# DLRM tower: separate PSUM banks for transposes and one-hot lookups, next tile's transposes spread between the dot units, and dot evacuation shared by VectorE and ScalarE

A Trainium2 kernel in raw Bass, reviewed for correctness before it was run.

## The reference

~~~python
import numpy as np
import jax
import jax.numpy as jnp
def _softmax(x, axis=-1):
    return jax.nn.softmax(x, axis=axis)
def _gelu(x):
    return jax.nn.gelu(x, approximate=True)
def _silu(x):
    return jax.nn.silu(x)
def _sigmoid(x):
    return jax.nn.sigmoid(x)
def _layernorm(x, axis=-1, eps=1e-05):
    m = jnp.mean(x, axis=axis, keepdims=True)
    v = jnp.var(x, axis=axis, keepdims=True)
    return (x - m) / jnp.sqrt(v + eps)
def _scatter_add(tgt, idx, src, axis=0):
    return tgt.at[idx].add(src)
def _segment_sum(src, seg, n):
    return jax.ops.segment_sum(src, seg, n)
kernel_name = 'mk_dlrm_tower_d1_rec_r8_2e50d0'
def setup_inputs(seed: int=0):
    np.random.seed(seed)
    _w = jnp.asarray
    def _rec_inputs():
        import jax
        import jax.numpy as jnp
        _tk = jax.random.key(seed)
        dense_ctx = jax.random.normal(jax.random.fold_in(_tk, 190), (2048, 16), jnp.float32)
        ids = jnp.stack([jax.random.randint(jax.random.fold_in(_tk, 200 + f), (2048,), 0, v, jnp.int32) for f, v in enumerate([1250, 12500, 1000, 1000, 1250, 1250, 1000, 1000, 1000, 125000, 12500, 12500, 1000, 12500, 1250, 12500, 1000, 1250, 1250, 1000, 12500, 1250, 1000, 12500, 1000, 12500, 1000])], axis=1)
        tbl_0 = 0.05 * jax.random.normal(jax.random.fold_in(_tk, 500 + 0), (1250, 128), jnp.float32)
        tbl_1 = 0.05 * jax.random.normal(jax.random.fold_in(_tk, 500 + 1), (12500, 128), jnp.float32)
        tbl_2 = 0.05 * jax.random.normal(jax.random.fold_in(_tk, 500 + 2), (1000, 128), jnp.float32)
        tbl_3 = 0.05 * jax.random.normal(jax.random.fold_in(_tk, 500 + 3), (1000, 128), jnp.float32)
        tbl_4 = 0.05 * jax.random.normal(jax.random.fold_in(_tk, 500 + 4), (1250, 128), jnp.float32)
        tbl_5 = 0.05 * jax.random.normal(jax.random.fold_in(_tk, 500 + 5), (1250, 128), jnp.float32)
        tbl_6 = 0.05 * jax.random.normal(jax.random.fold_in(_tk, 500 + 6), (1000, 128), jnp.float32)
        tbl_7 = 0.05 * jax.random.normal(jax.random.fold_in(_tk, 500 + 7), (1000, 128), jnp.float32)
        tbl_8 = 0.05 * jax.random.normal(jax.random.fold_in(_tk, 500 + 8), (1000, 128), jnp.float32)
        tbl_9 = 0.05 * jax.random.normal(jax.random.fold_in(_tk, 500 + 9), (125000, 128), jnp.float32)
        tbl_10 = 0.05 * jax.random.normal(jax.random.fold_in(_tk, 500 + 10), (12500, 128), jnp.float32)
        tbl_11 = 0.05 * jax.random.normal(jax.random.fold_in(_tk, 500 + 11), (12500, 128), jnp.float32)
        tbl_12 = 0.05 * jax.random.normal(jax.random.fold_in(_tk, 500 + 12), (1000, 128), jnp.float32)
        tbl_13 = 0.05 * jax.random.normal(jax.random.fold_in(_tk, 500 + 13), (12500, 128), jnp.float32)
        tbl_14 = 0.05 * jax.random.normal(jax.random.fold_in(_tk, 500 + 14), (1250, 128), jnp.float32)
        tbl_15 = 0.05 * jax.random.normal(jax.random.fold_in(_tk, 500 + 15), (12500, 128), jnp.float32)
        tbl_16 = 0.05 * jax.random.normal(jax.random.fold_in(_tk, 500 + 16), (1000, 128), jnp.float32)
        tbl_17 = 0.05 * jax.random.normal(jax.random.fold_in(_tk, 500 + 17), (1250, 128), jnp.float32)
        tbl_18 = 0.05 * jax.random.normal(jax.random.fold_in(_tk, 500 + 18), (1250, 128), jnp.float32)
        tbl_19 = 0.05 * jax.random.normal(jax.random.fold_in(_tk, 500 + 19), (1000, 128), jnp.float32)
        tbl_20 = 0.05 * jax.random.normal(jax.random.fold_in(_tk, 500 + 20), (12500, 128), jnp.float32)
        tbl_21 = 0.05 * jax.random.normal(jax.random.fold_in(_tk, 500 + 21), (1250, 128), jnp.float32)
        tbl_22 = 0.05 * jax.random.normal(jax.random.fold_in(_tk, 500 + 22), (1000, 128), jnp.float32)
        tbl_23 = 0.05 * jax.random.normal(jax.random.fold_in(_tk, 500 + 23), (12500, 128), jnp.float32)
        tbl_24 = 0.05 * jax.random.normal(jax.random.fold_in(_tk, 500 + 24), (1000, 128), jnp.float32)
        tbl_25 = 0.05 * jax.random.normal(jax.random.fold_in(_tk, 500 + 25), (12500, 128), jnp.float32)
        tbl_26 = 0.05 * jax.random.normal(jax.random.fold_in(_tk, 500 + 26), (1000, 128), jnp.float32)
        _rk = jax.random.fold_in(_tk, 7)
        W_top1 = 0.0521996 * jax.random.normal(jax.random.fold_in(_tk, 801), (367, 512), jnp.float32)
        W_top2 = 0.0441942 * jax.random.normal(jax.random.fold_in(_tk, 802), (512, 256), jnp.float32)
        W_top3 = 0.0625 * jax.random.normal(jax.random.fold_in(_tk, 803), (256, 1), jnp.float32)
        b_top1 = jnp.zeros((512,), jnp.float32)
        b_top2 = jnp.zeros((256,), jnp.float32)
        return (dense_ctx, ids, tbl_0, tbl_1, tbl_2, tbl_3, tbl_4, tbl_5, tbl_6, tbl_7, tbl_8, tbl_9, tbl_10, tbl_11, tbl_12, tbl_13, tbl_14, tbl_15, tbl_16, tbl_17, tbl_18, tbl_19, tbl_20, tbl_21, tbl_22, tbl_23, tbl_24, tbl_25, tbl_26, W_top1, b_top1, W_top2, b_top2, W_top3)
    dense_ctx, ids, tbl_0, tbl_1, tbl_2, tbl_3, tbl_4, tbl_5, tbl_6, tbl_7, tbl_8, tbl_9, tbl_10, tbl_11, tbl_12, tbl_13, tbl_14, tbl_15, tbl_16, tbl_17, tbl_18, tbl_19, tbl_20, tbl_21, tbl_22, tbl_23, tbl_24, tbl_25, tbl_26, W_top1, b_top1, W_top2, b_top2, W_top3 = _rec_inputs()
    def _L0_rec_setup():
        import jax, jax.numpy as jnp
        import numpy as np
        def _tri_indices(num_feas):
            return np.array([i * num_feas + j for j in range(1, num_feas) for i in range(j)], dtype=np.int32)
        key = jax.random.key(seed)
        batch, num_feas, embed_dim = (2048, 27, 128)
        inputs = jax.random.normal(key, (batch, num_feas, embed_dim), dtype=jnp.float32)
        return {'inputs': inputs, 'num_feas': num_feas}
    _L0_rec_all = _L0_rec_setup()
    _L0_rec_in = {k: v for k, v in _L0_rec_all.items() if k in ()}
    del _L0_rec_all
    return {'dense_ctx': dense_ctx, 'ids': ids, 'tbl_0': tbl_0, 'tbl_1': tbl_1, 'tbl_2': tbl_2, 'tbl_3': tbl_3, 'tbl_4': tbl_4, 'tbl_5': tbl_5, 'tbl_6': tbl_6, 'tbl_7': tbl_7, 'tbl_8': tbl_8, 'tbl_9': tbl_9, 'tbl_10': tbl_10, 'tbl_11': tbl_11, 'tbl_12': tbl_12, 'tbl_13': tbl_13, 'tbl_14': tbl_14, 'tbl_15': tbl_15, 'tbl_16': tbl_16, 'tbl_17': tbl_17, 'tbl_18': tbl_18, 'tbl_19': tbl_19, 'tbl_20': tbl_20, 'tbl_21': tbl_21, 'tbl_22': tbl_22, 'tbl_23': tbl_23, 'tbl_24': tbl_24, 'tbl_25': tbl_25, 'tbl_26': tbl_26, 'W_top1': W_top1, 'b_top1': b_top1, 'W_top2': W_top2, 'b_top2': b_top2, 'W_top3': W_top3}
def reference(dense_ctx, ids, tbl_0, tbl_1, tbl_2, tbl_3, tbl_4, tbl_5, tbl_6, tbl_7, tbl_8, tbl_9, tbl_10, tbl_11, tbl_12, tbl_13, tbl_14, tbl_15, tbl_16, tbl_17, tbl_18, tbl_19, tbl_20, tbl_21, tbl_22, tbl_23, tbl_24, tbl_25, tbl_26, W_top1, b_top1, W_top2, b_top2, W_top3):
    import jax
    import jax.numpy as jnp
    def _L0_rec_ref(inputs, num_feas):
        import jax, jax.numpy as jnp
        import numpy as np
        def _tri_indices(num_feas):
            return np.array([i * num_feas + j for j in range(1, num_feas) for i in range(j)], dtype=np.int32)
        dot = jnp.einsum('bnd,bmd->bnm', inputs, inputs)
        idx = jnp.asarray(_tri_indices(num_feas))
        flat = dot.reshape(inputs.shape[0], num_feas * num_feas)
        return flat[:, idx]
    e = jnp.stack([tbl_0[ids[:, 0]], tbl_1[ids[:, 1]], tbl_2[ids[:, 2]], tbl_3[ids[:, 3]], tbl_4[ids[:, 4]], tbl_5[ids[:, 5]], tbl_6[ids[:, 6]], tbl_7[ids[:, 7]], tbl_8[ids[:, 8]], tbl_9[ids[:, 9]], tbl_10[ids[:, 10]], tbl_11[ids[:, 11]], tbl_12[ids[:, 12]], tbl_13[ids[:, 13]], tbl_14[ids[:, 14]], tbl_15[ids[:, 15]], tbl_16[ids[:, 16]], tbl_17[ids[:, 17]], tbl_18[ids[:, 18]], tbl_19[ids[:, 19]], tbl_20[ids[:, 20]], tbl_21[ids[:, 21]], tbl_22[ids[:, 22]], tbl_23[ids[:, 23]], tbl_24[ids[:, 24]], tbl_25[ids[:, 25]], tbl_26[ids[:, 26]]], axis=1)
    z = _L0_rec_ref(e, 27)
    z = z.reshape(z.shape[0], -1)
    h = jnp.concatenate([z, dense_ctx], axis=1)
    h = jnp.maximum(h @ W_top1 + b_top1, 0.0)
    h = jnp.maximum(h @ W_top2 + b_top2, 0.0)
    y = h @ W_top3
    return y
_drawn_inputs = setup_inputs
def setup_inputs(seed=0):
    import zlib
    import numpy as np
    out = dict(_drawn_inputs(seed))
    spreads = {'b_top1': (0.0, 0.1), 'b_top2': (0.0, 0.1)}
    factors = {}
    for name, (base, spread) in spreads.items():
        noise = np.random.default_rng([zlib.crc32(name.encode()), seed]).standard_normal(out[name].shape)
        drawn = base * np.exp(spread * noise) if base else spread * noise
        out[name] = jnp.asarray(drawn.astype(out[name].dtype))
    for name, factor in factors.items():
        out[name] = (out[name] * factor).astype(out[name].dtype)
    return out
~~~

## The kernel before

This version passed the check below.

~~~python
import concourse.bass as bass
from concourse import mybir
from contextlib import ExitStack
P = 128
BATCH, D = 2048, 128
FEATURES = 27
DENSE = 16
SIZES = [1250, 12500, 1000, 1000, 1250, 1250, 1000, 1000, 1000, 125000, 12500, 12500, 1000, 12500, 1250,
         12500, 1000, 1250, 1250, 1000, 12500, 1250, 1000, 12500, 1000, 12500, 1000]
ONEHOT = [2, 3, 6, 7, 8, 12, 16, 19]
GATHERED = [f for f in range(FEATURES) if f not in ONEHOT]
SLOTS = GATHERED + ONEHOT
NG, NO = len(GATHERED), len(ONEHOT)
BLK = 256
BLOCKS = BATCH // BLK
TILES = BLK // P
QUAD = 4
NQ = BLK // QUAD
PAD = P // QUAD
VOCAB = 1000
CHUNKS = 8
VP = VOCAB // CHUNKS
HALF = CHUNKS // 2
GROUPS = [range(a, min(a + 4, NG)) for a in range(0, NG, 4)]
NGR = len(GROUPS)
PAIRS_OH = NO // 2
LEAD_UNITS = PAIRS_OH
BLOCK_UNITS = TILES * NGR + PAIRS_OH
QUADS_BANK = 4
UNIT_BANKS = 2
UNIT_Q = QUADS_BANK * UNIT_BANKS
UNITS = NQ // UNIT_Q
UNITS_TILE = UNITS // TILES
SQ = FEATURES * FEATURES
H1, H2 = 512, 256
M1, M2 = H1 // P, H2 // P
MLP_STEPS = M1 + M2 + 1
STRIDE = FEATURES + 1
KMAX = 13
I_CHUNKS = [(0, 9), (9, 18), (18, 26)]
DENSE_HALF = DENSE // 2
DENSE_AT = 9 * KMAX
FAR_AT = 8 * KMAX
K_ROWS = [DENSE_AT + DENSE_HALF, DENSE_AT + DENSE_HALF, FAR_AT + 13]
def onehot_unit(v):
    return NGR + v if v < 2 else 2 * NGR + v
def tile_unit(q, last):
    return q * (NGR + (0 if last else 2))
def build(nc, ids_gather, ids_onehot, dense, tables, w1, b1, w2, b2, w3, y):
    f32, f32r, i32 = mybir.dt.float32, mybir.dt.float32r, mybir.dt.int32
    ALU = mybir.AluOpType
    ACT = mybir.ActivationFunctionType
    dots_dram = nc.dram_tensor("dots_dram", (BLOCKS, SQ, QUAD, NQ), f32).ap()
    with ExitStack() as ctx:
        def sb(name, shape, dt):
            return ctx.enter_context(nc.sbuf_tensor(name, shape, dt))
        def pb(name, shape):
            return ctx.enter_context(nc.psum_tensor(name, shape, f32))
        def sem(name):
            return ctx.enter_context(nc.semaphore(name))
        tab_hi = sb("tab_hi", [P, NO, CHUNKS, D], f32r)
        tab_lo = sb("tab_lo", [P, NO, CHUNKS, D], f32r)
        emb = sb("emb", [P, 2, BLK, PAD], f32)
        rows = sb("rows", [P, TILES, NG, D], f32)
        idx = sb("idx", [P, 2 * TILES, NG], i32)
        idb = sb("idb", [P, 4, BLK], i32)
        mask = sb("mask", [P, 2, HALF, BLK], f32r)
        dots = sb("dots", [P, 2, FEATURES, NQ], f32)
        zT = sb("zT", [P, 2, 3, BLK], f32)
        w1_sb = sb("w1_sb", [P, 3, H1], f32)
        w2_sb = sb("w2_sb", [P, M1, H2], f32)
        w3_sb = sb("w3_sb", [P, M2], f32)
        b1_sb = sb("b1_sb", [P, M1], f32)
        b2_sb = sb("b2_sb", [P, M2], f32)
        h1 = sb("h1", [P, M1, BLK], f32)
        h2 = sb("h2", [P, M2, BLK], f32)
        y_sb = sb("y_sb", [1, 2, BLK], f32)
        ident = sb("ident", [P, P], f32)
        cmp_i = sb("cmp_i", [P, CHUNKS], i32)
        cmp = sb("cmp", [P, CHUNKS], f32)
        staged = emb[0:VP, 1, :, :].rearrange("p a s -> p (a s)").rearrange(
            "p (f n) -> p f n", f=NO)
        emb_ps = pb("emb_ps", [P, 2, 512])
        dots_ps = pb("dots_ps", [P, 2, UNIT_BANKS, 512])
        mlp_ps = pb("mlp_ps", [P, 2, 512])
        table_in = [sem(f"table_in{f}") for f in range(NO)]
        idx_in = [sem(f"idx_in{k}") for k in range(2 * TILES)]
        idb_in = [sem(f"idb_in{k}") for k in range(4)]
        weights_in = sem("weights_in")
        gathered = [[sem(f"gathered{q}_{g}") for g in range(NGR)] for q in range(TILES)]
        ident_zeroed = sem("ident_zeroed")
        ident_ready = sem("ident_ready")
        cmp_iota = sem("cmp_iota")
        cmp_ready = sem("cmp_ready")
        hi_ready = sem("hi_ready")
        lo_ready = sem("lo_ready")
        pads_zero = sem("pads_zero")
        mask_ready = sem("mask_ready")
        mask_used = sem("mask_used")
        tile_full = sem("tile_full")
        emb_ps_empty = sem("emb_ps_empty")
        dots_ps_full = sem("dots_ps_full")
        dots_ps_empty = sem("dots_ps_empty")
        mlp_ps_full = sem("mlp_ps_full")
        mlp_ps_empty = sem("mlp_ps_empty")
        dots_out = [sem(f"dots_out{k}") for k in range(2)]
        z_in = [sem(f"z_in{k}") for k in range(2)]
        MLP_CREDIT, DOTS_CREDIT, Y_CREDIT = MLP_STEPS, 1, 2
        dots_stored = sem("dots_stored")
        y_stored = sem("y_stored")
        y_out = [sem(f"y_out{k}") for k in range(2)]
        block = ctx.enter_context(nc.Block())
        def unit0(b):
            return LEAD_UNITS + BLOCK_UNITS * b
        def run_blocks(engine, step):
            step(0, 0, 0)
            with engine.Fori(0, BLOCKS // 2 - 1) as pair:
                step(2 * pair + 1, 1, pair)
                step(2 * pair + 2, 0, pair + 1)
            step(BLOCKS - 1, 1, BLOCKS // 2 - 1)
        def is_int(x, v):
            return isinstance(x, int) and x == v
        @block.sync
        def _(sp):
            sp.sem_inc(dots_stored, DOTS_CREDIT)
            sp.sem_inc(y_stored, Y_CREDIT)
            def load_idx(b, parity, nth):
                for q in range(TILES):
                    k = parity * TILES + q
                    sp.dma_start(idx[:, k, :], ids_gather[:, bass.ds((b * TILES + q) * NG, NG)]
                                 ).then_inc(idx_in[k], 16)
            def load_idb(b, f):
                sp.dma_start(idb[:, f % 4, :],
                             ids_onehot[f:f + 1, bass.ds(b * BLK, BLK)].broadcast_to([P, BLK])
                             ).then_inc(idb_in[f % 4], 16)
            def store_y(b, parity):
                sp.wait_ge(mlp_ps_empty, MLP_CREDIT + MLP_STEPS * (b + 1))
                sp.dma_start(y[0:1, bass.ds(b * BLK, BLK)], y_sb[0:1, parity, :]).then_inc(y_out[parity], 16)
            load_idx(0, 0, 0)
            for f in range(4):
                load_idb(0, f)
            for f in range(NO):
                for a, z in ((0, 112), (112, VP)):
                    sp.dma_start(staged[a:z, f, :],
                                 tables[ONEHOT[f]].rearrange("(p c) d -> p (c d)", c=CHUNKS)[a:z, :]
                                 ).then_inc(table_in[f], 16)
            row = 0
            for c in range(3):
                sp.dma_start(w1_sb[0:K_ROWS[c], c, :], w1[row:row + K_ROWS[c], :]).then_inc(weights_in, 16)
                row += K_ROWS[c]
            sp.dma_start(w2_sb[:, :, :], w2.rearrange("(m p) n -> p m n", p=P)).then_inc(weights_in, 16)
            sp.dma_start(w3_sb[:, :], w3).then_inc(weights_in, 16)
            sp.dma_start(b1_sb[:, :], b1).then_inc(weights_in, 16)
            sp.dma_start(b2_sb[:, :], b2).then_inc(weights_in, 16)
            for f in range(4, NO + 4):
                sp.wait_ge(mask_ready, 2 * (f - 4) + 2)
                load_idb(f // NO, f % NO)
            def step(b, parity, nth):
                last = is_int(b, BLOCKS - 1)
                if not last:
                    if not is_int(b, 0):
                        sp.wait_ge(tile_full, TILES * NGR * b)
                    load_idx(b + 1, 1 - parity, nth)
                    for f in range(4, NO + 4):
                        sp.wait_ge(mask_ready, 2 * (NO * (b + 1) + f - 4) + 2)
                        load_idb(b + 1 + f // NO, f % NO)
                if not is_int(b, 0):
                    store_y(b - 1, 1 - parity)
                sp.wait_ge(dots_ps_empty, UNITS * b + UNITS)
                square = dots_dram[bass.ds(b, 1), :, :, :].rearrange(
                    "o (i j) s g -> (o i) j s g", j=FEATURES)
                for s in range(QUAD):
                    sp.dma_start(square[:, :, s, :], dots[PAD * s:PAD * s + FEATURES, parity, :, :]
                                 ).then_inc(dots_out[parity], 16)
                if not is_int(b, 0):
                    sp.wait_ge(mlp_ps_empty, MLP_STEPS * b)
                sp.wait_ge(dots_out[parity], 16 * QUAD * (nth + 1))
                sp.sem_inc(dots_stored, 1)
                if not is_int(b, 0):
                    sp.wait_ge(y_out[1 - parity], 16 * (nth + (1 if parity == 1 else 0)))
                    sp.sem_inc(y_stored, 1)
                flat = dots_dram[bass.ds(b, 1), 0:STRIDE * 26, :, :].rearrange(
                    "o (i c) s g -> (o i) c (s g)", c=STRIDE)
                for c, (a, z) in enumerate(I_CHUNKS):
                    sp.dma_start(zT[0:(z - a) * KMAX, parity, c, :], flat[a:z, 1:KMAX + 1, :]
                                 ).then_inc(z_in[parity], 16)
                sp.dma_start(zT[FAR_AT:FAR_AT + 13, parity, 2, :], flat[0:13, KMAX + 1, :]
                             ).then_inc(z_in[parity], 16)
                for c in range(2):
                    sp.dma_start(zT[DENSE_AT:DENSE_AT + DENSE_HALF, parity, c, :],
                                 dense[c * DENSE_HALF:(c + 1) * DENSE_HALF, bass.ds(b * BLK, BLK)]
                                 ).then_inc(z_in[parity], 16)
            run_blocks(sp, step)
            store_y(BLOCKS - 1, 1)
            for k in range(2):
                sp.wait_ge(y_out[k], 16 * (BLOCKS // 2))
            for k in range(4):
                sp.wait_ge(idb_in[k], 16 * (2 * BLOCKS + 1))
        @block.gpsimd
        def _(pool):
            nc.gpsimd.iota(cmp_i[:, :], pattern=[[1, CHUNKS]], base=0, channel_multiplier=CHUNKS
                           ).then_inc(cmp_iota, 1)
            nc.gpsimd.memset(ident[:, :], 0.0).then_inc(ident_zeroed, 1)
            pool.wait_ge(ident_zeroed, 1)
            nc.gpsimd.affine_select(out=ident[:, :], in_=ident[:, :], compare_op=ALU.not_equal, fill=1.0,
                                    base=0, pattern=[[-1, P]], channel_multiplier=1).then_inc(ident_ready, 1)
            groups_read = pool.alloc_register("groups_read")
            idx_count = [pool.alloc_register(f"idx_count{k}") for k in range(2)]
            for reg in [groups_read] + idx_count:
                pool.reg_mov(reg, 0)
            def step(b, parity, nth):
                pool.reg_add(idx_count[parity], idx_count[parity], 16)
                for q in range(TILES):
                    k = parity * TILES + q
                    for g, group in enumerate(GROUPS):
                        if not is_int(b, 0):
                            pool.reg_add(groups_read, groups_read, 1)
                        pool.wait_ge(ident_ready, 1)
                        if g == 0:
                            pool.wait_ge(idx_in[k], idx_count[parity])
                        if not is_int(b, 0):
                            pool.wait_ge(tile_full, groups_read)
                        for r in group:
                            nc.gpsimd.indirect_dma_start(
                                rows[:, q, r, :], None, tables[GATHERED[r]][:, :],
                                bass.IndirectOffsetOnAxis(idx[:, k, r:r + 1], 0)).then_inc(gathered[q][g], 16)
            run_blocks(pool, step)
        @block.scalar
        def _(act):
            act.sem_inc(mlp_ps_empty, MLP_CREDIT)
            for f in range(NO):
                act.wait_ge(table_in[f], 32)
                nc.scalar.copy(tab_hi[0:VP, f, :, :], staged[:, f, :].rearrange("p (c d) -> p c d", c=CHUNKS)
                               ).then_inc(hi_ready, 1)
            def empty_onehot(b, offset, v, parity):
                act.wait_ge(mask_used, 2 * (NO * b + 2 * v + 2))
                nc.scalar.copy(emb[:, parity, :, NG + 2 * v:NG + 2 * v + 2],
                               emb_ps[:, offset % 2, :].rearrange("p (k b) -> p b k", k=2)
                               ).then_inc(emb_ps_empty, 1)
            def empty_tile(b, parity, q, last):
                for g, group in enumerate(GROUPS):
                    offset = tile_unit(q, last) + g
                    act.wait_ge(tile_full, TILES * NGR * b + NGR * q + g + 1)
                    k = len(group)
                    nc.scalar.copy(emb[:, parity, q * P:(q + 1) * P, group[0]:group[0] + k],
                                   emb_ps[:, offset % 2, 0:k * P].rearrange("p (k b) -> p b k", k=k)
                                   ).then_inc(emb_ps_empty, 1)
            def relu(b, m):
                act.wait_ge(mlp_ps_full, MLP_STEPS * b + m // 2 * 2 + 2)
                if m < M1:
                    out, bias, at = h1[:, m, :], b1_sb[:, m:m + 1], m
                else:
                    out, bias, at = h2[:, m - M1, :], b2_sb[:, m - M1:m - M1 + 1], m - M1
                nc.scalar.activation(out, mlp_ps[:, at // 2, at % 2 * BLK:(at % 2 + 1) * BLK], ACT.Relu,
                                     bias=bias).then_inc(mlp_ps_empty, 1)
            def empty_y(b, parity):
                act.wait_ge(mlp_ps_full, MLP_STEPS * b + MLP_STEPS)
                nc.scalar.copy(y_sb[0:1, parity, :].rearrange("p (g s) -> p g s", s=QUAD),
                               mlp_ps[0:1, 1, 0:BLK].rearrange("p (s g) -> p g s", s=QUAD)
                               ).then_inc(mlp_ps_empty, 1)
            for v in range(PAIRS_OH):
                empty_onehot(0, v, v, 0)
            act.wait_ge(weights_in, 16 * 7)
            act.wait_ge(pads_zero, 1)
            def step(b, parity, nth):
                first, last = is_int(b, 0), is_int(b, BLOCKS - 1)
                empty_tile(b, parity, 0, last)
                if not last:
                    empty_onehot(b + 1, onehot_unit(0), 0, 1 - parity)
                if not last:
                    empty_onehot(b + 1, onehot_unit(1), 1, 1 - parity)
                if not first:
                    for m in range(M1):
                        relu(b - 1, m)
                empty_tile(b, parity, 1, last)
                if not first:
                    for m in range(M1, M1 + M2):
                        relu(b - 1, m)
                if not last:
                    empty_onehot(b + 1, onehot_unit(2), 2, 1 - parity)
                if not first:
                    act.wait_ge(y_stored, b)
                    empty_y(b - 1, 1 - parity)
                if not last:
                    empty_onehot(b + 1, onehot_unit(3), 3, 1 - parity)
            run_blocks(act, step)
            for m in range(M1 + M2):
                relu(BLOCKS - 1, m)
            act.wait_ge(y_stored, BLOCKS)
            empty_y(BLOCKS - 1, 1)
        @block.vector
        def _(dve):
            nc.vector.memset(emb[:, 0, :, FEATURES:PAD], 0.0)
            dve.wait_ge(cmp_iota, 1)
            nc.vector.tensor_copy(cmp[:, :], cmp_i[:, :]).then_inc(cmp_ready, 1)
            dve.wait_ge(cmp_ready, 1)
            def masks(b, f, ids_before):
                dve.wait_ge(idb_in[f % 4], 16 * (ids_before + 1))
                for h in range(2):
                    n = 2 * (NO * b + f) + h
                    if not (isinstance(n, int) and n < 2):
                        dve.wait_ge(mask_used, n - 1)
                    for c in range(HALF):
                        at = h * HALF + c
                        made = nc.vector.tensor_scalar(mask[0:VP, h, c, :], idb[0:VP, f % 4, :],
                                                       cmp[0:VP, at:at + 1], None, ALU.is_equal)
                    made.then_inc(mask_ready, 1)
            for f in range(NO):
                dve.wait_ge(hi_ready, f + 1)
                nc.vector.tensor_tensor(
                    tab_lo[0:VP, f, :, :].rearrange("p c d -> p (c d)"), staged[:, f, :],
                    tab_hi[0:VP, f, :, :].rearrange("p c d -> p (c d)").bitcast(f32),
                    ALU.subtract).then_inc(lo_ready, 1)
                masks(0, f, f // 4)
            dve.wait_ge(lo_ready, NO)
            nc.vector.memset(emb[:, 1, :, FEATURES:PAD], 0.0).then_inc(pads_zero, 1)
            def step(b, parity, nth):
                last = is_int(b, BLOCKS - 1)
                if not is_int(b, 0):
                    dve.wait_ge(dots_stored, b)
                for u in range(UNITS):
                    if not last:
                        masks(b + 1, u, (b + 1) * (NO // 4) + u // 4)
                    dve.wait_ge(dots_ps_full, UNITS * b + u + 1)
                    for s in range(QUAD):
                        a, z = PAD * s, PAD * s + FEATURES
                        src = dots_ps[a:z, u % 2, :, 0:QUADS_BANK * QUAD * FEATURES].rearrange(
                            "p a (c t j) -> p a c t j", c=QUADS_BANK, t=QUAD)[:, :, :, s, :]
                        dst = dots[a:z, parity, :, u * UNIT_Q:(u + 1) * UNIT_Q].rearrange(
                            "p j (a c) -> p a c j", a=UNIT_BANKS)
                        taken = nc.vector.tensor_copy(dst, src)
                    taken.then_inc(dots_ps_empty, 1)
            run_blocks(dve, step)
        @block.tensor
        def _(pe):
            def onehot(b, f, n, offset):
                if f % 2 == 0 and not (isinstance(n, int) and n < 2):
                    pe.wait_ge(emb_ps_empty, n - 1)
                out = emb_ps[:, offset % 2, f % 2 * BLK:(f % 2 + 1) * BLK]
                for h in range(2):
                    pe.wait_ge(mask_ready, 2 * (NO * b + f) + h + 1)
                    for c in range(HALF):
                        at = h * HALF + c
                        nc.tensor.matmul(out, tab_hi[0:VP, f, at, :], mask[0:VP, h, c, :],
                                         start=(at == 0), stop=False)
                        done = nc.tensor.matmul(out, tab_lo[0:VP, f, at, :], mask[0:VP, h, c, :],
                                                start=False, stop=(at == CHUNKS - 1))
                    done.then_inc(mask_used, 1)
            def tile(b, q, nth, last):
                for g, group in enumerate(GROUPS):
                    offset = tile_unit(q, last) + g
                    pe.wait_ge(emb_ps_empty, unit0(b) + offset - 1)
                    pe.wait_ge(gathered[q][g], 16 * len(group) * (b + 1))
                    for i, r in enumerate(group):
                        done = nc.tensor.transpose(emb_ps[:, offset % 2, i * P:(i + 1) * P], rows[:, q, r, :],
                                                   ident[:, :])
                    done.then_inc(tile_full, 1)
            def dot_unit(b, parity, u):
                n = UNITS * b + u
                if not (isinstance(n, int) and n < 2):
                    pe.wait_ge(dots_ps_empty, n - 1)
                for i in range(UNIT_Q):
                    at = (u * UNIT_Q + i) * QUAD
                    col = i % QUADS_BANK * QUAD * FEATURES
                    done = nc.tensor.matmul(
                        dots_ps[:, u % 2, i // QUADS_BANK, col:col + QUAD * FEATURES].rearrange(
                            "p (t j) -> p t j", t=QUAD),
                        emb[:, parity, at:at + QUAD, :], emb[:, parity, at:at + QUAD, 0:FEATURES],
                        start=True, stop=True)
                done.then_inc(dots_ps_full, 1)
            def layer1(b, parity, nth):
                pe.wait_ge(z_in[parity], 16 * 6 * (nth + 1))
                pe.wait_ge(mlp_ps_empty, MLP_CREDIT + MLP_STEPS * b)
                for m in range(M1):
                    for c in range(3):
                        done = nc.tensor.matmul(mlp_ps[:, m // 2, m % 2 * BLK:(m % 2 + 1) * BLK],
                                                w1_sb[0:K_ROWS[c], c, m * P:(m + 1) * P],
                                                zT[0:K_ROWS[c], parity, c, :], start=(c == 0), stop=(c == 2))
                    done.then_inc(mlp_ps_full, 1)
            def layer2(b):
                pe.wait_ge(mlp_ps_empty, MLP_CREDIT + MLP_STEPS * b + M1)
                for m in range(M2):
                    for c in range(M1):
                        done = nc.tensor.matmul(mlp_ps[:, 0, m * BLK:(m + 1) * BLK],
                                                w2_sb[:, c, m * P:(m + 1) * P], h1[:, c, :],
                                                start=(c == 0), stop=(c == M1 - 1))
                    done.then_inc(mlp_ps_full, 1)
            def layer3(b):
                pe.wait_ge(mlp_ps_empty, MLP_CREDIT + MLP_STEPS * b + M1 + M2)
                for c in range(M2):
                    done = nc.tensor.matmul(mlp_ps[0:1, 1, 0:BLK], w3_sb[:, c:c + 1], h2[:, c, :],
                                            start=(c == 0), stop=(c == M2 - 1))
                done.then_inc(mlp_ps_full, 1)
            for f in range(NO):
                pe.wait_ge(lo_ready, f + 1)
                onehot(0, f, f // 2, f // 2)
            pe.wait_ge(ident_ready, 1)
            pe.wait_ge(weights_in, 16 * 7)
            pe.wait_ge(pads_zero, 1)
            def step(b, parity, nth):
                first, last = is_int(b, 0), is_int(b, BLOCKS - 1)
                for q in range(TILES):
                    tile(b, q, nth, last)
                    pe.wait_ge(emb_ps_empty, unit0(b) + tile_unit(q, last) + NGR)
                    for i in range(UNITS_TILE):
                        u = q * UNITS_TILE + i
                        dot_unit(b, parity, u)
                        if not last:
                            v = u // 2
                            onehot(b + 1, u, unit0(b) + onehot_unit(v), onehot_unit(v))
                        if not first:
                            if u == 3:
                                layer1(b - 1, 1 - parity, nth - (1 if parity == 0 else 0))
                            if u == 4:
                                layer2(b - 1)
                            if u == 5:
                                layer3(b - 1)
            run_blocks(pe, step)
            layer1(BLOCKS - 1, 1, BLOCKS // 2 - 1)
            layer2(BLOCKS - 1)
            layer3(BLOCKS - 1)
def pair_column(a, c):
    i, j = min(a, c), max(a, c)
    return j * (j - 1) // 2 + i
def layer1_rows():
    pairs = FEATURES * (FEATURES - 1) // 2
    def pair(row):
        return pair_column(SLOTS[row // FEATURES], SLOTS[row % FEATURES])
    order = []
    for c, (a, z) in enumerate(I_CHUNKS):
        order += [pair(STRIDE * i + k) for i in range(a, z) for k in range(1, KMAX + 1)]
        if c < 2:
            order += [pairs + c * DENSE_HALF + i for i in range(DENSE_HALF)]
    order += [pair(STRIDE * i + KMAX + 1) for i in range(13)]
    return order
def kernel(**inputs):
    import numpy as _np
    import concourse.bacc as _bacc
    from concourse import mybir as _mybir
    from concourse.bass_utils import run_bass_kernel_spmd as _run
    nc = _bacc.Bacc("TRN2", target_bir_lowering=False, num_devices=1)
    ids = _np.asarray(inputs["ids"])
    arrays = {
        "ids_gather": ids.reshape(BATCH // P, P, FEATURES)[:, :, GATHERED].transpose(1, 0, 2).reshape(P, -1),
        "ids_onehot": _np.concatenate([ids[:, ONEHOT].T, ids[:BLK, ONEHOT].T], axis=1),
        "dense": _np.asarray(inputs["dense_ctx"]).reshape(BLOCKS, NQ, QUAD, DENSE).transpose(
            3, 0, 2, 1).reshape(DENSE, BATCH),
        "w1": _np.asarray(inputs["W_top1"])[layer1_rows(), :],
        "b1": _np.asarray(inputs["b_top1"]).reshape(M1, P).T,
        "w2": _np.asarray(inputs["W_top2"]),
        "b2": _np.asarray(inputs["b_top2"]).reshape(M2, P).T,
        "w3": _np.asarray(inputs["W_top3"]).reshape(M2, P).T,
    }
    for f in range(FEATURES):
        arrays[f"tbl_{f}"] = _np.asarray(inputs[f"tbl_{f}"])
    arrays = {k: _np.ascontiguousarray(v) for k, v in arrays.items()}
    aps = {k: nc.dram_tensor(k, v.shape, _mybir.dt.from_np(v.dtype), kind="ExternalInput").ap()
           for k, v in arrays.items()}
    y = nc.dram_tensor("y", (1, BATCH), _mybir.dt.float32, kind="ExternalOutput").ap()
    build(nc, aps["ids_gather"], aps["ids_onehot"], aps["dense"], [aps[f"tbl_{f}"] for f in range(FEATURES)],
          aps["w1"], aps["b1"], aps["w2"], aps["b2"], aps["w3"], y)
    r = _run(nc, [arrays], core_ids=[0])
    return r.results[0]["y"].reshape(BATCH, 1)
~~~

## The change

The change lets TensorE run ahead. The groups of the next tile are transposed one at a time between the dot-product units instead of as a burst before them, and transposes and one-hot lookups each get a PSUM bank and counters of their own. Dot products are now emptied by two engines: VectorE takes samples 0 and 1 of each quad, ScalarE takes samples 2 and 3, and each engine signals its own semaphore. The GpSimd gather counters are started at their first wait value so that less register arithmetic stands in front of the waits.

~~~diff
--- before.py
+++ after.py
@@ -23,10 +23,8 @@
 HALF = CHUNKS // 2
 GROUPS = [range(a, min(a + 4, NG)) for a in range(0, NG, 4)]
 NGR = len(GROUPS)
 PAIRS_OH = NO // 2
-LEAD_UNITS = PAIRS_OH
-BLOCK_UNITS = TILES * NGR + PAIRS_OH
 QUADS_BANK = 4
 UNIT_BANKS = 2
 UNIT_Q = QUADS_BANK * UNIT_BANKS
 UNITS = NQ // UNIT_Q
@@ -41,12 +39,9 @@
 DENSE_HALF = DENSE // 2
 DENSE_AT = 9 * KMAX
 FAR_AT = 8 * KMAX
 K_ROWS = [DENSE_AT + DENSE_HALF, DENSE_AT + DENSE_HALF, FAR_AT + 13]
-def onehot_unit(v):
-    return NGR + v if v < 2 else 2 * NGR + v
-def tile_unit(q, last):
-    return q * (NGR + (0 if last else 2))
+assert NGR == UNITS_TILE + 1
 def build(nc, ids_gather, ids_onehot, dense, tables, w1, b1, w2, b2, w3, y):
     f32, f32r, i32 = mybir.dt.float32, mybir.dt.float32r, mybir.dt.int32
     ALU = mybir.AluOpType
     ACT = mybir.ActivationFunctionType
@@ -79,9 +74,10 @@
         cmp_i = sb("cmp_i", [P, CHUNKS], i32)
         cmp = sb("cmp", [P, CHUNKS], f32)
         staged = emb[0:VP, 1, :, :].rearrange("p a s -> p (a s)").rearrange(
             "p (f n) -> p f n", f=NO)
-        emb_ps = pb("emb_ps", [P, 2, 512])
+        tile_ps = pb("tile_ps", [P, 512])
+        onehot_ps = pb("onehot_ps", [P, 512])
         dots_ps = pb("dots_ps", [P, 2, UNIT_BANKS, 512])
         mlp_ps = pb("mlp_ps", [P, 2, 512])
         table_in = [sem(f"table_in{f}") for f in range(NO)]
         idx_in = [sem(f"idx_in{k}") for k in range(2 * TILES)]
@@ -96,12 +92,14 @@
         lo_ready = sem("lo_ready")
         pads_zero = sem("pads_zero")
         mask_ready = sem("mask_ready")
         mask_used = sem("mask_used")
-        tile_full = sem("tile_full")
-        emb_ps_empty = sem("emb_ps_empty")
+        tile_ps_full = sem("tile_ps_full")
+        tile_ps_empty = sem("tile_ps_empty")
+        onehot_ps_empty = sem("onehot_ps_empty")
         dots_ps_full = sem("dots_ps_full")
-        dots_ps_empty = sem("dots_ps_empty")
+        dots_ps_empty_v = sem("dots_ps_empty_v")
+        dots_ps_empty_s = sem("dots_ps_empty_s")
         mlp_ps_full = sem("mlp_ps_full")
         mlp_ps_empty = sem("mlp_ps_empty")
         dots_out = [sem(f"dots_out{k}") for k in range(2)]
         z_in = [sem(f"z_in{k}") for k in range(2)]
@@ -109,16 +107,24 @@
         dots_stored = sem("dots_stored")
         y_stored = sem("y_stored")
         y_out = [sem(f"y_out{k}") for k in range(2)]
         block = ctx.enter_context(nc.Block())
-        def unit0(b):
-            return LEAD_UNITS + BLOCK_UNITS * b
         def run_blocks(engine, step):
             step(0, 0, 0)
             with engine.Fori(0, BLOCKS // 2 - 1) as pair:
                 step(2 * pair + 1, 1, pair)
                 step(2 * pair + 2, 0, pair + 1)
             step(BLOCKS - 1, 1, BLOCKS // 2 - 1)
+        def empty_dots(copy, engine, b, parity, u, samples, empty):
+            engine.wait_ge(dots_ps_full, UNITS * b + u + 1)
+            for s in samples:
+                a, z = PAD * s, PAD * s + FEATURES
+                src = dots_ps[a:z, u % 2, :, 0:QUADS_BANK * QUAD * FEATURES].rearrange(
+                    "p a (c t j) -> p a c t j", c=QUADS_BANK, t=QUAD)[:, :, :, s, :]
+                dst = dots[a:z, parity, :, u * UNIT_Q:(u + 1) * UNIT_Q].rearrange(
+                    "p j (a c) -> p a c j", a=UNIT_BANKS)
+                taken = copy(dst, src)
+            taken.then_inc(empty, 1)
         def is_int(x, v):
             return isinstance(x, int) and x == v
         @block.sync
         def _(sp):
@@ -158,16 +164,17 @@
             def step(b, parity, nth):
                 last = is_int(b, BLOCKS - 1)
                 if not last:
                     if not is_int(b, 0):
-                        sp.wait_ge(tile_full, TILES * NGR * b)
+                        sp.wait_ge(tile_ps_full, TILES * NGR * b)
                     load_idx(b + 1, 1 - parity, nth)
                     for f in range(4, NO + 4):
                         sp.wait_ge(mask_ready, 2 * (NO * (b + 1) + f - 4) + 2)
                         load_idb(b + 1 + f // NO, f % NO)
                 if not is_int(b, 0):
                     store_y(b - 1, 1 - parity)
-                sp.wait_ge(dots_ps_empty, UNITS * b + UNITS)
+                sp.wait_ge(dots_ps_empty_v, UNITS * b + UNITS)
+                sp.wait_ge(dots_ps_empty_s, UNITS * b + UNITS)
                 square = dots_dram[bass.ds(b, 1), :, :, :].rearrange(
                     "o (i j) s g -> (o i) j s g", j=FEATURES)
                 for s in range(QUAD):
                     sp.dma_start(square[:, :, s, :], dots[PAD * s:PAD * s + FEATURES, parity, :, :]
@@ -205,22 +212,21 @@
             nc.gpsimd.affine_select(out=ident[:, :], in_=ident[:, :], compare_op=ALU.not_equal, fill=1.0,
                                     base=0, pattern=[[-1, P]], channel_multiplier=1).then_inc(ident_ready, 1)
             groups_read = pool.alloc_register("groups_read")
             idx_count = [pool.alloc_register(f"idx_count{k}") for k in range(2)]
-            for reg in [groups_read] + idx_count:
-                pool.reg_mov(reg, 0)
+            pool.reg_mov(groups_read, 1)
+            for reg in idx_count:
+                pool.reg_mov(reg, 16)
             def step(b, parity, nth):
-                pool.reg_add(idx_count[parity], idx_count[parity], 16)
                 for q in range(TILES):
                     k = parity * TILES + q
                     for g, group in enumerate(GROUPS):
-                        if not is_int(b, 0):
-                            pool.reg_add(groups_read, groups_read, 1)
                         pool.wait_ge(ident_ready, 1)
                         if g == 0:
                             pool.wait_ge(idx_in[k], idx_count[parity])
                         if not is_int(b, 0):
-                            pool.wait_ge(tile_full, groups_read)
+                            pool.wait_ge(tile_ps_full, groups_read)
+                            pool.reg_add(groups_read, groups_read, 1)
                         for r in group:
                             nc.gpsimd.indirect_dma_start(
                                 rows[:, q, r, :], None, tables[GATHERED[r]][:, :],
                                 bass.IndirectOffsetOnAxis(idx[:, k, r:r + 1], 0)).then_inc(gathered[q][g], 16)
@@ -231,21 +237,18 @@
             for f in range(NO):
                 act.wait_ge(table_in[f], 32)
                 nc.scalar.copy(tab_hi[0:VP, f, :, :], staged[:, f, :].rearrange("p (c d) -> p c d", c=CHUNKS)
                                ).then_inc(hi_ready, 1)
-            def empty_onehot(b, offset, v, parity):
+            def empty_onehot(b, parity, v):
                 act.wait_ge(mask_used, 2 * (NO * b + 2 * v + 2))
                 nc.scalar.copy(emb[:, parity, :, NG + 2 * v:NG + 2 * v + 2],
-                               emb_ps[:, offset % 2, :].rearrange("p (k b) -> p b k", k=2)
-                               ).then_inc(emb_ps_empty, 1)
-            def empty_tile(b, parity, q, last):
-                for g, group in enumerate(GROUPS):
-                    offset = tile_unit(q, last) + g
-                    act.wait_ge(tile_full, TILES * NGR * b + NGR * q + g + 1)
-                    k = len(group)
-                    nc.scalar.copy(emb[:, parity, q * P:(q + 1) * P, group[0]:group[0] + k],
-                                   emb_ps[:, offset % 2, 0:k * P].rearrange("p (k b) -> p b k", k=k)
-                                   ).then_inc(emb_ps_empty, 1)
+                               onehot_ps[:, :].rearrange("p (k b) -> p b k", k=2)).then_inc(onehot_ps_empty, 1)
+            def empty_group(b, parity, q, g):
+                act.wait_ge(tile_ps_full, NGR * (TILES * b + q) + g + 1)
+                k = len(GROUPS[g])
+                nc.scalar.copy(emb[:, parity, q * P:(q + 1) * P, GROUPS[g][0]:GROUPS[g][0] + k],
+                               tile_ps[:, 0:k * P].rearrange("p (k b) -> p b k", k=k)
+                               ).then_inc(tile_ps_empty, 1)
             def relu(b, m):
                 act.wait_ge(mlp_ps_full, MLP_STEPS * b + m // 2 * 2 + 2)
                 if m < M1:
                     out, bias, at = h1[:, m, :], b1_sb[:, m:m + 1], m
@@ -258,32 +261,40 @@
                 nc.scalar.copy(y_sb[0:1, parity, :].rearrange("p (g s) -> p g s", s=QUAD),
                                mlp_ps[0:1, 1, 0:BLK].rearrange("p (s g) -> p g s", s=QUAD)
                                ).then_inc(mlp_ps_empty, 1)
             for v in range(PAIRS_OH):
-                empty_onehot(0, v, v, 0)
+                empty_onehot(0, 0, v)
+            for g in range(NGR):
+                empty_group(0, 0, 0, g)
             act.wait_ge(weights_in, 16 * 7)
             act.wait_ge(pads_zero, 1)
             def step(b, parity, nth):
                 first, last = is_int(b, 0), is_int(b, BLOCKS - 1)
-                empty_tile(b, parity, 0, last)
-                if not last:
-                    empty_onehot(b + 1, onehot_unit(0), 0, 1 - parity)
-                if not last:
-                    empty_onehot(b + 1, onehot_unit(1), 1, 1 - parity)
-                if not first:
-                    for m in range(M1):
-                        relu(b - 1, m)
-                empty_tile(b, parity, 1, last)
-                if not first:
-                    for m in range(M1, M1 + M2):
-                        relu(b - 1, m)
-                if not last:
-                    empty_onehot(b + 1, onehot_unit(2), 2, 1 - parity)
-                if not first:
-                    act.wait_ge(y_stored, b)
-                    empty_y(b - 1, 1 - parity)
-                if not last:
-                    empty_onehot(b + 1, onehot_unit(3), 3, 1 - parity)
+                act.wait_ge(dots_stored, b)
+                for u in range(UNITS):
+                    q, i = u // UNITS_TILE, u % UNITS_TILE
+                    empty_dots(nc.scalar.copy, act, b, parity, u, (2, 3), dots_ps_empty_s)
+                    if q == 0:
+                        empty_group(b, parity, 1, i)
+                    elif not last:
+                        empty_group(b + 1, 1 - parity, 0, i)
+                    if not last and u % 2 == 1:
+                        empty_onehot(b + 1, 1 - parity, u // 2)
+                    if i == UNITS_TILE - 1:
+                        if q == 0:
+                            empty_group(b, parity, 1, NGR - 1)
+                        elif not last:
+                            empty_group(b + 1, 1 - parity, 0, NGR - 1)
+                    if not first:
+                        if u == 3:
+                            for m in range(M1):
+                                relu(b - 1, m)
+                        if u == 4:
+                            for m in range(M1, M1 + M2):
+                                relu(b - 1, m)
+                        if u == 5:
+                            act.wait_ge(y_stored, b)
+                            empty_y(b - 1, 1 - parity)
             run_blocks(act, step)
             for m in range(M1 + M2):
                 relu(BLOCKS - 1, m)
             act.wait_ge(y_stored, BLOCKS)
@@ -315,29 +326,20 @@
             dve.wait_ge(lo_ready, NO)
             nc.vector.memset(emb[:, 1, :, FEATURES:PAD], 0.0).then_inc(pads_zero, 1)
             def step(b, parity, nth):
                 last = is_int(b, BLOCKS - 1)
-                if not is_int(b, 0):
-                    dve.wait_ge(dots_stored, b)
+                dve.wait_ge(dots_stored, b)
                 for u in range(UNITS):
                     if not last:
                         masks(b + 1, u, (b + 1) * (NO // 4) + u // 4)
-                    dve.wait_ge(dots_ps_full, UNITS * b + u + 1)
-                    for s in range(QUAD):
-                        a, z = PAD * s, PAD * s + FEATURES
-                        src = dots_ps[a:z, u % 2, :, 0:QUADS_BANK * QUAD * FEATURES].rearrange(
-                            "p a (c t j) -> p a c t j", c=QUADS_BANK, t=QUAD)[:, :, :, s, :]
-                        dst = dots[a:z, parity, :, u * UNIT_Q:(u + 1) * UNIT_Q].rearrange(
-                            "p j (a c) -> p a c j", a=UNIT_BANKS)
-                        taken = nc.vector.tensor_copy(dst, src)
-                    taken.then_inc(dots_ps_empty, 1)
+                    empty_dots(nc.vector.tensor_copy, dve, b, parity, u, (0, 1), dots_ps_empty_v)
             run_blocks(dve, step)
         @block.tensor
         def _(pe):
-            def onehot(b, f, n, offset):
-                if f % 2 == 0 and not (isinstance(n, int) and n < 2):
-                    pe.wait_ge(emb_ps_empty, n - 1)
-                out = emb_ps[:, offset % 2, f % 2 * BLK:(f % 2 + 1) * BLK]
+            def onehot(b, f):
+                if f % 2 == 0 and not (is_int(b, 0) and f == 0):
+                    pe.wait_ge(onehot_ps_empty, PAIRS_OH * b + f // 2)
+                out = onehot_ps[:, f % 2 * BLK:(f % 2 + 1) * BLK]
                 for h in range(2):
                     pe.wait_ge(mask_ready, 2 * (NO * b + f) + h + 1)
                     for c in range(HALF):
                         at = h * HALF + c
@@ -345,21 +347,21 @@
                                          start=(at == 0), stop=False)
                         done = nc.tensor.matmul(out, tab_lo[0:VP, f, at, :], mask[0:VP, h, c, :],
                                                 start=False, stop=(at == CHUNKS - 1))
                     done.then_inc(mask_used, 1)
-            def tile(b, q, nth, last):
-                for g, group in enumerate(GROUPS):
-                    offset = tile_unit(q, last) + g
-                    pe.wait_ge(emb_ps_empty, unit0(b) + offset - 1)
-                    pe.wait_ge(gathered[q][g], 16 * len(group) * (b + 1))
-                    for i, r in enumerate(group):
-                        done = nc.tensor.transpose(emb_ps[:, offset % 2, i * P:(i + 1) * P], rows[:, q, r, :],
-                                                   ident[:, :])
-                    done.then_inc(tile_full, 1)
+            def tile_group(b, q, g):
+                n = NGR * (TILES * b + q) + g
+                if not is_int(n, 0):
+                    pe.wait_ge(tile_ps_empty, n)
+                pe.wait_ge(gathered[q][g], 16 * len(GROUPS[g]) * (b + 1))
+                for i, r in enumerate(GROUPS[g]):
+                    done = nc.tensor.transpose(tile_ps[:, i * P:(i + 1) * P], rows[:, q, r, :], ident[:, :])
+                done.then_inc(tile_ps_full, 1)
             def dot_unit(b, parity, u):
                 n = UNITS * b + u
                 if not (isinstance(n, int) and n < 2):
-                    pe.wait_ge(dots_ps_empty, n - 1)
+                    pe.wait_ge(dots_ps_empty_v, n - 1)
+                    pe.wait_ge(dots_ps_empty_s, n - 1)
                 for i in range(UNIT_Q):
                     at = (u * UNIT_Q + i) * QUAD
                     col = i % QUADS_BANK * QUAD * FEATURES
                     done = nc.tensor.matmul(
@@ -392,30 +394,39 @@
                                             start=(c == 0), stop=(c == M2 - 1))
                 done.then_inc(mlp_ps_full, 1)
             for f in range(NO):
                 pe.wait_ge(lo_ready, f + 1)
-                onehot(0, f, f // 2, f // 2)
+                onehot(0, f)
             pe.wait_ge(ident_ready, 1)
+            for g in range(NGR):
+                tile_group(0, 0, g)
             pe.wait_ge(weights_in, 16 * 7)
             pe.wait_ge(pads_zero, 1)
             def step(b, parity, nth):
                 first, last = is_int(b, 0), is_int(b, BLOCKS - 1)
-                for q in range(TILES):
-                    tile(b, q, nth, last)
-                    pe.wait_ge(emb_ps_empty, unit0(b) + tile_unit(q, last) + NGR)
-                    for i in range(UNITS_TILE):
-                        u = q * UNITS_TILE + i
-                        dot_unit(b, parity, u)
-                        if not last:
-                            v = u // 2
-                            onehot(b + 1, u, unit0(b) + onehot_unit(v), onehot_unit(v))
-                        if not first:
-                            if u == 3:
-                                layer1(b - 1, 1 - parity, nth - (1 if parity == 0 else 0))
-                            if u == 4:
-                                layer2(b - 1)
-                            if u == 5:
-                                layer3(b - 1)
+                def next_tile_group(q, g):
+                    if q == 0:
+                        tile_group(b, 1, g)
+                    elif not last:
+                        tile_group(b + 1, 0, g)
+                for u in range(UNITS):
+                    q, i = u // UNITS_TILE, u % UNITS_TILE
+                    if i == 0:
+                        pe.wait_ge(tile_ps_empty, NGR * (TILES * b + q + 1))
+                        pe.wait_ge(onehot_ps_empty, PAIRS_OH * (b + 1))
+                    dot_unit(b, parity, u)
+                    next_tile_group(q, i)
+                    if not last:
+                        onehot(b + 1, u)
+                    if i == UNITS_TILE - 1:
+                        next_tile_group(q, NGR - 1)
+                    if not first:
+                        if u == 3:
+                            layer1(b - 1, 1 - parity, nth - (1 if parity == 0 else 0))
+                        if u == 4:
+                            layer2(b - 1)
+                        if u == 5:
+                            layer3(b - 1)
             run_blocks(pe, step)
             layer1(BLOCKS - 1, 1, BLOCKS // 2 - 1)
             layer2(BLOCKS - 1)
             layer3(BLOCKS - 1)
~~~

## The check

The check is the build for the chip, then a run in the instruction-level simulator with its race detector on. The run must end, and the outputs must be finite and agree with the reference within bounds. The ways it can end:

A. it passes
B. a data race: two accesses to the same memory (SBUF, PSUM or DRAM) that nothing orders, a PSUM bank conflict among them
C. a semaphore race: a wait that different increments can meet, or an increment or clear that is not ordered with a wait and can change what the wait sees
D. deadlock or hang: instructions wait on each other for ever, whether the build finds the cycle, the simulator stops, or the run times out
E. NaN or inf turns up in an output or on the way
F. wrong values: finite, but they differ from the reference by more than the check allows
G. a read of memory that was never written or still holds another tile's data, or an access out of bounds
H. the build refuses the kernel: no space, an operand or instruction that the hardware rules do not allow, or a check of the builder such as low-precision accumulation
I. the chip stops the program with an error

## The review, before the run

**PSUM space and banks.** `tile_ps` 1 + `onehot_ps` 1 + `dots_ps` 4 + `mlp_ps` 2 = 8 banks, which fits. VectorE reads partitions 0–26 and 32–58 of a dots bank while ScalarE reads 64–90 and 96–122. The Trainium skill's PSUM page says that different quadrants of one bank may be accessed together, so the split is legal. PE reuses a dots slot only after both `dots_ps_empty_v` and `dots_ps_empty_s` reach `n - 1`. Safe.

**tile_ps.** Group n waits `tile_ps_empty >= n`, and ScalarE empties the groups in the same (b, q, g) order. Five groups per half come from four units plus one extra, as asserted. Safe.

**onehot_ps.** For even f, PE waits `PAIRS_OH * b + f // 2`, and ScalarE empties pair v after `mask_used >= 2 * (NO * b + 2 * v + 2)`. Safe.

**emb.** At u = 0 and u = 4 PE waits `NGR * (TILES * b + q + 1)` and `PAIRS_OH * (b + 1)`. ScalarE writes the other parity only after `dots_ps_full` has passed that parity's last unit. Tile 1 is filled in rows 128–255 while units 0–3 read rows 0–127. `staged` aliases parity 1, and ScalarE waits `pads_zero` before writing there. Safe.

**dots.** Both writers wait `dots_stored >= b`. With one credit that means block b−2 was stored. SP waits on both empty semaphores before the store. Safe.

**Deadlock.** Per unit, PE and ScalarE agree on the order dot, group, one-hot, fifth group, MLP. Masks for unit u need the one-hot of unit u−1 and their ids from SP. `y_stored >= b` needs only SP step b−2. No cycle found.

**Gather counters, the least trusted place.** `groups_read` starts at 1 and grows after each wait. Block b, tile q, group g therefore waits `10(b-1) + 5q + g + 1`, which is right for reuse of `rows`.

`idx_count` now starts at 16 through `pool.reg_mov(reg, 16)`. The line `pool.reg_add(idx_count[parity], idx_count[parity], 16)` is gone and nothing replaces it. Every `pool.wait_ge(idx_in[k], idx_count[parity])` therefore waits for 16. Blocks 0 and 1 are right. Block 2 needs 32 on `idx_in[0]` but is satisfied by block 0's load.

The other wait does not cover the gap:
- Block 2's first gather then needs only `tile_ps_full >= 11`, which PE reaches at u = 4 of block 0.
- `load_idx(2)` is issued in SP step 1, after SP step 0 has waited for both dots empties to reach 8, that is, unit 7 of block 0.
- SP's guard, `tile_ps_full >= 10`, proves only that block 0's gathers are finished.

The indirect gather's read of `idx[:, 0, r:r + 1]` and the DMA write of `idx[:, 0, :]` thus have no order between them. The gather will most likely use block 0's ids.

The same happens for every later block. Nothing waits for the count of `load_idx(2)` at all. The DMA page of the Trainium skill says that sharing a queue does not order two DMAs and that only the full completion count does.

The values would be wrong too, but an active race detector should stop the run first. A complaint about `idx_in` itself is possible: its increments for blocks 2 and 4 are no longer separated by a wait for 32.

**Operands.** ScalarE copies with three free dimensions at start partitions 64 and 96. These look acceptable. `wait_ge(dots_stored, 0)` is trivially met.

**Numerics.** The ScalarE copy is plain fp32, and the layer order is unchanged.

Chances: A 4, B 71, C 10, D 2, E 1, F 8, G 1, H 3, I 0.

Forecast: B

## The result

The version failed with a data race.

~~~text
RaceCondition: Single-core race (core 0)
WRITE(idx) without proper synchronization with prior op READ(idx) that updates gathered0_0 to 144, but this WRITE only waited on gathered0_0 >= 128. The current op is SDMA packets on HWDGE queue of SP (qSPDynamicHW) engines 0,1,2,3,4,5,6,7,8,9,10,11,12,13,14,15 (#57 on engine 0).
Prior Instruction I-841 :  PL DMACopy out=[dt.float32@rows_set:[[4864, 128], [1, 128]]] in=[dt.float32@tbl_0_set:[[128, 1250], [1, 128]], dt.int32@idx_set:[[76, 128], [1, 1]], R[Pool_last_index_839]] queue=qPoolDynamic mode=Copy oob_is_err=True cce_op=AluOpType.bypass single_packet=False ant_dge_precooked=False  update:S[gathered0_0]+=16
Current Instruction I-151 :  SP DMACopy out=[dt.int32@idx_set:[[76, 128], [1, 19]], R64[SP_bcreg0_lo:SP_bcreg0_hi]] in=[dt.int32@ids_gather_set:R[SP_tmp_149][[304, 128], [1, 19]], R64[SP_bcreg0_lo:SP_bcreg0_hi]] queue=qSPDynamicHW mode=Copy oob_is_err=True cce_op=AluOpType.bypass single_packet=False ant_dge_precooked=True  update:S[idx_in0]+=16
~~~

## The repair

A later version passed the same check. Against the failing version:

~~~diff
--- before.py
+++ after.py
@@ -230,6 +230,7 @@
                             nc.gpsimd.indirect_dma_start(
                                 rows[:, q, r, :], None, tables[GATHERED[r]][:, :],
                                 bass.IndirectOffsetOnAxis(idx[:, k, r:r + 1], 0)).then_inc(gathered[q][g], 16)
+                pool.reg_add(idx_count[parity], idx_count[parity], 16)
             run_blocks(pool, step)
         @block.scalar
         def _(act):
~~~

## Why

**The fault.** The failing version starts each `idx_count` register with `pool.reg_mov(reg, 16)` and drops `pool.reg_add(idx_count[parity], idx_count[parity], 16)` from the head of the step. `groups_read` kept its add, moved behind its wait, and yields the same values as before. `idx_count` got no add in exchange. It stays 16, so `pool.wait_ge(idx_in[k], idx_count[parity])` asks for 16 in every block.

`idx` has four slots, two per parity, so block 2 reuses the slots of block 0. Its wait needs 32 on `idx_in[0]`. With 16 it is met by `load_idx(0, 0, 0)`, long before `load_idx(2)`.

**The message, counted out.** Group 0 has four gathers, so `gathered0_0` rises by 64 per block. Blocks 0 and 1 bring it to 128, so the update to 144 is the first gather of block 2. The operand fits: `tbl_0`, index column 0 of slot 0.

GpSimd may start that gather once `tile_ps_full >= 11`, since block 1 uses the values 1 to 10. PE reaches 11 at u = 4 of block 0: five groups before the step, five at u = 0 to 3, then `tile_group(b + 1, 0, 0)`.

The write goes to slot 0 from SP and knows only `gathered0_0 >= 128`. That is `load_idx(2)` in SP step 1:
- Step 0 ended behind `sp.wait_ge(dots_ps_empty_v, UNITS * b + UNITS)`, which means unit 7 of block 0. Before that unit PE had passed block 1's wait for 128.
- `load_idx(4)` would have stood behind `tile_ps_full >= 30` and so known 192.
- SP issues 57 DMAs before step 1, so `#57` fits if the count starts at zero.

The gather of block 2 therefore came, in the simulator's order, before the load that was to supply its ids. Nothing orders the two. The tool reports it as an unsynchronised write after a read, but the missing wait is on the reader's side.

**The repair.** One line, `pool.reg_add(idx_count[parity], idx_count[parity], 16)`, now at the end of the step. With a start of 16, the nth block of a parity (from zero) waits for 16 · (nth + 1), the same values as in the version before the change. Block 2 waits for 32, so its gathers read after `load_idx(2)` has landed.

The other direction was already guarded. `sp.wait_ge(tile_ps_full, TILES * NGR * b)` puts each load that reuses a slot behind the gathers that were to read the old contents. The repair is a cure: it restores the data dependence itself, and the repaired version passed, values included.

The split of `emb_ps` into `tile_ps` and `onehot_ps`, the two `dots_ps_empty` semaphores, the shared `empty_dots` and the new unit order are unchanged by the repair and are not the fault; the new unit order bears on how early the gather may start and on the 128 in the message.

**Not settled.** The run stopped at the race, so the wrong output is not shown. By the code, at least the reported gather of block 2 would have looked up block 0's ids. Whether the detector would also have objected to `load_idx(2)` against `load_idx(4)`, or to `idx_in` itself, is not run.

## On a chip

Yes, by the code: the wait is already met, so a gather can read the ids of two blocks earlier, and since the slot and column belong to the same table the stale ids are in bounds and the output would be silently wrong. The DMA page of the Trainium skill supports this, as only the completion count of a DMA tells a later reader that its data has landed. No chip run is shown.

## The review in hindsight

The review was right in letter, line and buffer. The deciding step was to follow the register instead of trusting the tidy-up: "Every `pool.wait_ge(idx_in[k], idx_count[parity])` therefore waits for 16." It then checked whether the other wait closed the gap, and the count to `tile_ps_full >= 11` at u = 4 of block 0, against a load issued after unit 7, showed that it did not.

One detail was left unsaid. The review wrote of the guard `tile_ps_full >= 10` that it "proves only that block 0's gathers are finished", which is true of that guard. The tool shows 128, so the write was also ordered after block 1's gathers of that group. The wait for unit 7, which the review itself had named, carries that. It changes nothing, because block 1 uses other slots and the racing gather is block 2's.

## What to carry to other kernels

When a running wait threshold is changed from "add, then wait" to "start at the first value", write out its values for the first three uses of each buffer slot; a lost add leaves the first value right, and here it shows when a slot is used a second time. With double buffering and a counter for each buffer, as here, the first two blocks do not show it, so check the third. A race reported as a write after a read can come from a reader that ran too early, so work out from the counts in the message which trip each side belongs to before adding a guard to the writer. Only a DMA's full completion count, not a part of it, shows that its data has landed, so let each reuse wait for its own multiple of 16, as here; where two DMAs in flight share that semaphore, wait for the total of both, since one can otherwise fill the other's count.
